# A change to a kernel

A Trainium2 kernel in Tile. Each change is traced through the code before it is run; then its result is given, and at the end why.

## The inputs

From the reference program:

~~~python
kernel_name = 'mk_perceiver_d1_seqx_r4_2cb2ee'
~~~

The reference program's inputs, by name, type and shape:

~~~text
x: float32 [16, 64, 1024]
ctx_4096: float32 [16, 1024, 1024]
L0_xattn_Wq: float32 [1024, 1024]
L0_xattn_Wk: float32 [1024, 256]
L0_xattn_Wv: float32 [1024, 256]
L0_xattn_Wo: float32 [1024, 1024]
L0_attn_wq: float32 [1024, 1024]
L0_attn_bq: float32 [1024]
L0_attn_wk: float32 [1024, 256]
L0_attn_bk: float32 [256]
L0_attn_wv: float32 [1024, 256]
L0_attn_bv: float32 [256]
L0_ffn_w_gate: float32 [2752, 1024]
L0_ffn_w_up: float32 [2752, 1024]
L0_ffn_w_down: float32 [1024, 2752]
L0_ffn_s_gate: float32 [1]
L0_ffn_s_up: float32 [1]
L0_ffn_s_down: float32 [1]
~~~

## The kernel

This version passes the check below. Parts that the changes do not touch are left out, as marked.

~~~python
import math
from contextlib import ExitStack
import numpy as np
import concourse.bass as bass
import concourse.tile as tile
from concourse import bass_isa, mybir
from concourse.masks import make_identity
from concourse._compat import with_exitstack
F32 = mybir.dt.float32
BF = mybir.dt.bfloat16
F8 = mybir.dt.float8e4
AF = mybir.ActivationFunctionType
ALU = mybir.AluOpType
AX = mybir.AxisListType
PSUM = bass.MemoryType.PSUM
DRAM = bass.MemoryType.DRAM
P = 128
DIM = 1024
B = 16
NQ = 64
NK = 1024
NT = B * NQ // P
KC = DIM // P
HD = 32
KVD = 256
INTER = 2752
NCH = 8
CW = INTER // NCH
NIC = (INTER + P - 1) // P
LAST = INTER - (NIC - 1) * P
NW = INTER * DIM
EPS = 1e-5
SCALE = HD ** -0.5
SQRT7 = math.sqrt(7.0)
MAGIC = 12582912.0
ARENA = 201.125
# ... lines 37 to 58 left out
):
    nc = tc.nc
    const = ctx.enter_context(tc.tile_pool(name="const", bufs=1))
    small = ctx.enter_context(tc.tile_pool(name="small", bufs=6))
    arenap = ctx.enter_context(tc.tile_pool(name="arena", bufs=1))
    ps_t = ctx.enter_context(tc.tile_pool(name="ps_t", bufs=1, space=PSUM))
    ps_m = ctx.enter_context(tc.tile_pool(name="ps_m", bufs=1, space=PSUM))
    ps_w_closed = ExitStack()
    ps_w = ps_w_closed.enter_context(tc.tile_pool(name="ps_w", bufs=1, space=PSUM))
    turns = {"t": 0, "m": 0, "four": 0}
    def t_tile(shape, dtype, name, n=None):
        turns["t"] ^= 1
        n = turns["t"] if n is None else n
        return ps_t.tile(shape, dtype, tag=f"t{n}", name=name)
    def m_tile(name):
        turns["m"] ^= 1
        return ps_m.tile([P, 512], F32, tag=f"m{turns['m']}", name=name)
    def four_tile(name):
        turns["four"] = (turns["four"] + 1) % 4
        if turns["four"] < 2:
            return ps_m.tile([P, 512], F32, tag=f"m{turns['four']}", name=name)
        return t_tile([P, 512], F32, name, turns["four"] - 2)
    def bank(n, name):
        if n == 2:
            return t_tile([P, 512], F32, name, 1)
        return ps_m.tile([P, 512], F32, tag=f"m{n}", name=name)
    arena = arenap.tile([P, int(ARENA * 256)], F32, name="arena")
    def place(kb, shape, dtype=F32):
        first, n = round(kb * 256), math.prod(shape) * mybir.dt.size(dtype)
        a = arena[:, first : first + (n + 3) // 4]
        if dtype != F32:
            a = a.bitcast(dtype)
        a = a[:, : math.prod(shape)]
        if len(shape) > 1:
            names = [f"a{i}" for i in range(len(shape))]
            sizes = dict(zip(names[1:], shape[1:]))
            a = a.rearrange(f"p ({' '.join(names)}) -> p {' '.join(names)}", **sizes)
        return a
    class Ring:
        def __init__(self, *kbs):
            self.kbs, self.n = kbs, 0
        def next(self, shape, dtype=F32):
            kb = self.kbs[self.n % len(self.kbs)]
            self.n += 1
            return place(kb, shape, dtype)
    ident = const.tile([P, P], F32, name="ident")
    make_identity(nc, ident)
    ident_b = const.tile([P, P], BF, name="ident_b")
    neg_half = const.tile([P, 1], F32, name="neg_half")
    nc.gpsimd.memset(neg_half, -0.5)
    ones = const.tile([P, HD], F32, name="ones")
    nc.vector.memset(ones, 1.0)
    pick = const.tile([P, 2, HD], F32, name="pick")
# ... lines 112 to 114 left out
    minus = const.tile([P, P], BF, name="minus")
    nc.vector.memset(minus, -1.0)
    bq_sb = const.tile([P, 8], F32, name="bq_sb")
    bk_sb = const.tile([P, 2], F32, name="bk_sb")
    asum = const.tile([P, 3, 2 * NCH], F32, name="asum")
    tot = const.tile([P, 3], F32, name="tot")
    wmean = const.tile([P, 3], F32, name="wmean")
    inverse = const.tile([P, 3], F32, name="inverse")
    magic = const.tile([P, 2], F32, name="magic")
    for i, c in enumerate((MAGIC, -MAGIC)):
        nc.vector.memset(magic[:, i : i + 1], c)
    wscale = const.tile([P, 3], F32, name="wscale")
    beta = const.tile([P, NT], F32, name="beta")
    cgate = const.tile([P, NT], F32, name="cgate")
    cup = const.tile([P, NT], F32, name="cup")
    dram = ctx.enter_context(tc.tile_pool(name="dram", bufs=1, space=DRAM))
    ternary = [
        [dram.tile([P, INTER], F8, name=f"ternary{m}_{c}") for c in range(NCH)] for m in range(2)
    ]
    ternary_d = dram.tile([NCH, P, INTER], F8, name="ternary2")
    ternary.append([ternary_d[c] for c in range(NCH)])
    spilled = [dram.tile([P, DIM], F32, name=f"spilled{t}") for t in range(NT)]
    results = [dram.tile([P, DIM], F32, name=f"results{t}") for t in range(NT - 2)]
    tops2 = [dram.tile([2, 2048], F32, name=f"tops2_{i}") for i in range(2)]
    tops = [dram.tile([1, 1024], F32, name=f"tops{i}") for i in range(2)]
    def layernorm(dst, src, name):
        made = []
        return [
            lambda: made.append(layernorm_scale(src, name)),
            lambda: nc.vector.tensor_scalar(
                dst, src, made[0][0][:, 0:1], made[0][1], ALU.subtract, ALU.mult
            ),
        ]
    def layernorm_scale(src, name):
        stats = small.tile([P, 2, 6], F32, tag="stats", name=f"st_{name}")
        for i in range(2):
            nc.vector.bn_stats(stats[:, i, :], src[:, bass.ts(i, 512)])
        mv = small.tile([P, 2], F32, tag="mv", name=f"mv_{name}")
        nc.vector.bn_aggr(mv, stats.rearrange("p a b -> p (a b)"))
        ve = small.tile([P, 1], F32, tag="ve", name=f"ve_{name}")
        nc.vector.tensor_scalar_add(ve, mv[:, 1:2], EPS)
        rstd = small.tile([P, 1], F32, tag="rstd", name=f"rs_{name}")
        nc.gpsimd.tensor_tensor(rstd, ve, neg_half, ALU.pow)
        return mv, rstd
    early = [place(16 * half, [4, 2, 2, 4, NQ]) for half in range(2)]
    two_tiles = [place(4 * i, [2, 2, 4 * NQ]) for i in range(2)]
    two_outputs = [place(4 * i, [2, 4, 2, NQ]) for i in range(2)]
    outputs = [place(8 + 4 * t if t < 6 else 4 * (t - 6), [2, 4, P]) for t in range(NT)]
    qa = [place(16 * g, [B * 4 * NQ]) for g in range(2)]
    queries = [a.rearrange("p (b r q) -> p b r q", r=4, q=NQ) for a in qa]
# ... lines 165 to 180 left out
    def load_x(dst, t):
        nc.sync.dma_start(dst, x[bass.ts(t, P), :])
    def load(src):
        st = stream.next([KC, 512])
        nc.sync.dma_start(st, src)
        return st
    def load_queries(st, src, engine, pieces):
        n = 4 // pieces
        for i in range(pieces):
            engine.dma_start(st[:, i * n : (i + 1) * n], src[:, i * n : (i + 1) * n])
        return st
    def matmul_steps(out, lhsT, rhs, done, pieces=2):
        made = []
        def piece(i):
            if i == 0:
                made.append(out())
            for k in range(i * KC // pieces, (i + 1) * KC // pieces):
                nc.tensor.matmul(
                    made[0], lhsT=lhsT(k), rhs=rhs(k), start=(k == 0), stop=(k == KC - 1)
                )
            if i == pieces - 1:
                done(made[0])
        return [lambda i=i: piece(i) for i in range(pieces)]
    wkvs = place(96, [KC, 512])
    first = stream.next([KC, 512])
    for k in range(KC):
        nc.sync.dma_start(first[:, k, :], ctxT[0, 0, :, k, :])
        nc.scalar.dma_start(wkvs[:, k, :], wkv[:, k, :])
    nc.scalar.copy(ident_b, ident)
    for t in range(NT // 2):
        load_x(x1[t], t)
    wqs = [load_queries(place(144, [4, KC, P]), wq[0], nc.sync, 2)]
    second = load(ctxT[0, 1])
    wqs.append(load_queries(place(160, [4, KC, P]), wq[1], nc.sync, 1))
    for t in range(NT // 2, NT):
        load_x(x1[t], t)
    for i, s in enumerate((sg, su, sd)):
        nc.sync.dma_start(wscale[:, i : i + 1], s.to_broadcast([P, 1]))
    nc.sync.dma_start(bq_sb, bq)
    nc.sync.dma_start(bk_sb, bk)
    def transposed(dst, xn, name, tile, engines):
        for i in range(2):
            tp = tile(f"{name}_{i}")
            tp = tp.rearrange("p (k q) -> p k q", k=4)
            for k in range(4):
                nc.tensor.transpose(tp[:, k, :], xn[:, bass.ts(i * 4 + k, P)], ident)
            if engines[i] == "act":
                nc.scalar.copy(dst[i], tp)
            else:
                nc.vector.tensor_copy(dst[i], tp)
    def tt_tile(name):
        return t_tile([P, 512], F32, name)
    n1T = [[place(kb + 8 * i, [4, 512]) for i in range(2)] for kb in (48, 64)]
    n1s = x1
    def transpose1(t):
        cols = bass.ts(t % 4, P)
        dst = [a[:, :, cols] for a in n1T[t // 4]]
        transposed(dst, n1s[t], f"n1p_{t}", tt_tile, ("act", "act"))
    def query(half, g, r, xT):
        dst = early[half][:, :, g, :, r, :]
        return matmul_steps(
            lambda: m_tile(f"q_{half}_{g}_{r}"),
            lambda k: wqs[g][:, r, k, :],
            lambda k: xT[k // 4][:, k % 4, :],
            lambda ps: nc.scalar.mul(
                dst, ps.rearrange("p (t b q) -> p t b q", b=2, q=NQ), SCALE
            ),
        )
    ctx_halves = {(0, 0): first, (0, 1): second}
    def load_context(b, h):
        ctx_halves[b, h] = load(ctxT[b, h])
    def project(b):
# ... lines 253 to 255 left out
        def keys(h, g):
            return matmul_steps(
                lambda: m_tile(f"k_{b}_{h}_{g}"),
                lambda k: wkvs[:, k, bass.ts(g, P)],
                lambda k: ctx_halves[b, h][:, k, :],
                lambda ps: nc.scalar.copy(kT[:, g, bass.ts(h, 512)], ps),
            )
        def values(h, kt):
            ps = m_tile(f"v_{b}_{h}_{kt}")
            for k in range(KC):
                nc.tensor.matmul(
                    ps[:, :KVD],
                    lhsT=ctx_halves[b, h][:, k, bass.ts(kt, P)],
                    rhs=wkvs[:, k, KVD:],
                    start=(k == 0),
                    stop=(k == KC - 1),
                )
            nc.scalar.copy(v[:, h * 4 + kt, :], ps[:, :KVD])
# ... lines 274 to 277 left out
    def weight_sums():
        b11, b21 = (wkvs[:, 4 * i : 4 * i + 4, 0:P] for i in range(2))
        b12, b22 = (wkvs[:, 4 * i : 4 * i + 4, P : 2 * P] for i in range(2))
        s, t, z7, z4 = (w_sums[:, i] for i in range(4))
        nc.vector.tensor_tensor(s, b11, b12, ALU.subtract)
        nc.vector.tensor_tensor(z7, b12, b22, ALU.subtract)
        nc.vector.tensor_tensor(t, b22, s, ALU.add)
        nc.vector.tensor_tensor(z4, b21, t, ALU.subtract)
    def quarter(b, h, i):
        return ctxT[b, h, :, 4 * i : 4 * i + 4, :]
    def begin_chain(b):
        nc.sync.dma_start(chained, quarter(b, 1, 0))
    def begin_pair(b):
        nc.sync.dma_start(paired, quarter(b, 1, 0))
    def add_to_chain(b, h, i):
        nc.gpsimd.dma_start(chained, quarter(b, h, i), accum_op=ALU.add)
    def add_to_pair(b):
        nc.gpsimd.dma_start(paired, quarter(b, 0, 0), accum_op=ALU.add)
    later = []
    def project_fast(b):
# ... lines 298 to 300 left out
        held = {}
# ... lines 302 to 309 left out
            def piece(i):
                if i == 0 and first:
                    held[n] = bank(n, f"{name}_{b}")
                for k in (2 * i, 2 * i + 1):
                    nc.tensor.matmul(
                        held[n],
                        lhsT=weights[:, k, :],
                        rhs=what()[:, k, :],
                        start=(first and k == 0),
                        stop=(k == 3),
                        skip_group_check=not first,
                    )
                if i == 1:
                    done(held[n])
            return [lambda: piece(0), lambda: piece(1)]
        def values(h, kts, n):
            def piece(i):
                if i == 0:
                    held[n] = bank(n, f"v_{b}_{h}_{kts[0]}")
                at, half = divmod(i, 2)
                for k in range(4 * half, 4 * half + 4):
                    nc.tensor.matmul(
                        held[n][:, bass.ts(at, KVD)],
                        lhsT=ctx_halves[b, h][:, k, bass.ts(kts[at], P)],
                        rhs=wkvs[:, k, KVD:],
                        start=(k == 0),
                        stop=(k == KC - 1),
                    )
                if i == 2 * len(kts) - 1:
                    nc.scalar.copy(
                        v[:, h * 4 + kts[0] : h * 4 + kts[-1] + 1, :],
                        held[n].rearrange("p (k c) -> p k c", c=KVD)[:, : len(kts)],
                    )
            return [lambda i=i: piece(i) for i in range(2 * len(kts))]
        def copy(out):
            return lambda ps: nc.scalar.copy(out, ps)
        def after_z7(ps):
            nc.vector.tensor_tensor(k21, ps, k12, ALU.subtract)
            nc.gpsimd.tensor_tensor(k22, k21, k22, ALU.subtract)
        z5 = product("z5", z_bank, s, lambda: chained, copy(k22))
        p1 = product("p1", x_bank, b11, lambda: whole(0, 0), copy(k12))
# ... lines 351 to 369 left out
    def project_first(kT, v):
        keys = [m_tile(f"k_first_{g}") for g in range(2)]
        vs = [ps_w.tile([P, 2, 2, 256], F32, tag=f"w{h}", name=f"v_first_{h}") for h in range(2)]
        for k in range(KC):
            for g in range(2):
                nc.tensor.matmul(
# ... lines 376 to 378 left out
                    start=(k == 0),
                    stop=(k == KC - 1),
                )
            for kt in range(4):
                nc.tensor.matmul(
# ... lines 384 to 386 left out
                    start=(k == 0),
                    stop=(k == KC - 1),
                )
        for g in range(2):
# ... lines 391 to 394 left out
    HALF = INTER // 2
    pieces_of_w = [(m, c) for m in range(3) for c in range(2 * NCH)]
    loaded = []
    def half_of(a, c):
        return a[:, (c % 2) * HALF : (c % 2 + 1) * HALF]
    def weight_source(m, c):
        whole = wd_flat[c // 2] if m == 2 else (wg, wu)[m][c // 2].rearrange("p k o -> p (k o)")
        return half_of(whole, c)
    def load_piece(i):
        if i < 2 * len(pieces_of_w):
            m, c = pieces_of_w[i % len(pieces_of_w)]
            st = ws_ring.next([HALF])
            nc.sync.dma_start(st, weight_source(m, c))
            loaded.append((i, m, c, st))
    def treat_piece():
# ... lines 410 to 412 left out
        if i < len(pieces_of_w):
            nc.scalar.activation(st, st, AF.Abs, accum_out=asum[:, m, c : c + 1])
        else:
            nc.scalar.activation(
                st, st, AF.Identity, scale=inverse[:, m : m + 1], bias=magic[:, 0:1]
# ... lines 418 to 423 left out
    def thresholds():
        nc.vector.tensor_reduce(tot, asum, AX.X, ALU.add)
        nc.gpsimd.partition_all_reduce(wmean, tot, P, bass_isa.ReduceOp.add)
    def thresholds_end():
        nc.vector.tensor_scalar_mul(wmean, wmean, 1.0 / NW)
        nc.vector.tensor_scalar_add(inverse, wmean, EPS)
        nc.vector.reciprocal(inverse, inverse)
        nc.vector.tensor_tensor(wscale, wscale, wmean, ALU.mult)
        for i in range(2):
            load_piece(len(pieces_of_w) + i)
    def in_parts(to, m):
        rest = small.tile([P, 32], F32, tag="rest")
        rest = rest[:, : math.prod(m.shape[1:])].rearrange("p (a b) -> p a b", b=m.shape[2])
        nc.vector.tensor_copy(to[:, :, :, 0], m)
        nc.vector.tensor_tensor(rest, m, to[:, :, :, 0], ALU.subtract)
        nc.vector.tensor_copy(to[:, :, :, 1], rest)
        nc.vector.tensor_tensor(to[:, :, :, 2], rest, to[:, :, :, 1], ALU.subtract)
    class Unit:
        def __init__(self, n, kT, v):
            self.n, self.b, self.g, self.kT, self.v = n, n // 2, n % 2, kT, v
            self.pts = []
        def by_key(self, i):
            ws = [
                ps_w.tile([P, 2, 2, 256], F32, tag=f"w{h}", name=f"t_{self.n}_{i}_{h}")
                for h in range(2)
            ]
            for a in range(2):
                for jj in range(4):
                    rows = bass.ts(jj, HD)
                    nc.tensor.matmul(
                        ws[jj // 2][:, jj % 2, a, :],
                        lhsT=self.kT[rows, self.g, bass.ts(i * 2 + a, P)],
                        rhs=two_tiles[self.b // 2 % 2][rows, self.g, self.b % 2, :],
                        start=True,
                        stop=True,
                    )
            pt = p_ring.next([4, 2, 256])
            self.pts.append(pt)
            for turn in range(2):
                mine, other = turn, 1 - turn
                nc.scalar.copy(pt[:, 2 * mine : 2 * mine + 2], ws[mine])
                m = most[:, bass.ts(other, 512)].rearrange("p (j c) -> p j c", j=2)
                w = ws[other]
                if i == 0:
                    nc.vector.tensor_reduce(m, w.rearrange("p j a c -> p j c a"), AX.X, ALU.max)
                else:
                    for a in range(2):
                        nc.vector.tensor_tensor(m, w[:, :, a], m, ALU.max)
        def reduce(self):
            nc.vector.transpose(blocks, most)
            top = small.tile([P, HD], F32, tag="top", name=f"top_{self.n}")
            nc.vector.tensor_reduce(
                top, blocks.rearrange("p (b k) -> p b k", k=HD), AX.X, ALU.max
            )
            for i in range(4):
                nc.vector.transpose(quarters[0:HD, i, :], top[bass.ts(i, HD), :])
            nc.vector.tensor_reduce(
                turned_top[0:HD], quarters[0:HD].rearrange("p i q -> p q i"), AX.X, ALU.max
            )
        def spread(self):
            row = tops[self.n % 2]
            nc.sync.dma_start(row.rearrange("o (n c) -> (o n) c", n=HD), turned_top[0:HD])
            nc.sync.dma_start(shift_by, tops[self.n % 2].to_broadcast([P, 1024]))
        def exponentials(self, i):
            pt = self.pts[i]
            by = shift_by.rearrange("p (j c) -> p j c", j=4)[:, :, None, :]
            nc.vector.tensor_tensor(pt, pt, by.to_broadcast([P, 4, 2, 256]), ALU.subtract)
            nc.scalar.activation(pt, pt, AF.Exp)
        def sums(self, i):
            pt = self.pts[i]
            if i == 0:
                nc.gpsimd.tensor_tensor(acc, pt[:, :, 0], pt[:, :, 1], ALU.add)
            else:
                for a in range(2):
                    nc.gpsimd.tensor_tensor(acc, acc, pt[:, :, a], ALU.add)
        def values(self, waves):
            if waves[0] == 0:
                self.po = t_tile([P, 512], F32, f"o_{self.n}", 0)
            for i in waves:
                for a in range(2):
                    kt = i * 2 + a
                    for jj in range(4):
                        nc.tensor.matmul(
                            self.po[bass.ts(jj, HD), 0:256],
                            lhsT=self.v[:, kt, bass.ts(self.g * 4 + jj, HD)],
                            rhs=self.pts[i][:, jj, a, :],
                            start=(kt == 0),
                            stop=(kt == 7),
                        )
        def finish(self):
            for jj in range(4):
                nc.tensor.matmul(
                    self.po[bass.ts(jj, HD), 256:512],
                    lhsT=ones,
                    rhs=acc[:, jj, :],
                    start=True,
                    stop=True,
                )
        def quotients(self):
            nc.vector.reciprocal(rs, self.po[:, 256:512])
            view = two_outputs[self.b // 2 % 2][:, self.g]
            split = lambda a: a.rearrange("p (r q) -> p r q", q=NQ)
            if self.b % 2 == 0:
                nc.vector.tensor_tensor(aside[self.g], self.po[:, 0:256], rs, ALU.mult)
            else:
                nc.vector.tensor_tensor(
                    view[:, :, 1, :], split(self.po[:, 0:256]), split(rs), ALU.mult
                )
                nc.gpsimd.tensor_copy(view[:, :, 0, :], split(aside[self.g]))
    wos = []
    def project_out(t, h):
        cols = bass.ts(h, 512)
        return matmul_steps(
            lambda: m_tile(f"wo_{t}_{h}"),
            lambda k: outputs[t][:, k // 4, k % 4, :],
            lambda k: wos[h][:, k, :],
            lambda ps: nc.vector.tensor_tensor(xs[t][:, cols], ps, xs[t][:, cols], ALU.add),
            pieces=4,
        )
# ... lines 543 to 556 left out
    bv_sb = place(192.75, [KVD])
    wkvs2 = place(32, [KC, 512])
    wqs2 = []
    swap = [(i + HD // 2) % HD for i in range(HD)]
    def norm2(t):
        n2s[t] = n2_ring.next([DIM])
        for step in layernorm(n2s[t], xs[t], f"n2_{t}"):
            step()
    def transpose2(t, tile):
        half, tl = t // 4, t % 4
        cols = bass.ts(tl, P)
        transposed([a[:, :, cols] for a in n2T[half]], n2s[t], f"n2p_{t}", tile, ("act", "dve"))
    def rotary(dst, ps, bias):
        split = lambda a: a.rearrange("p (b q) -> p b q", q=NQ)
        cos, sin = (
            rope_sb[:, None, i * NQ : (i + 1) * NQ].to_broadcast([P, 8, NQ]) for i in range(2)
        )
        biased, turned = biased_ring.next([512]), turned_ring.next([512])
        nc.scalar.activation(biased, ps, AF.Identity, bias=bias)
        nc.vector.stream_shuffle(turned, biased, swap)
        nc.vector.tensor_tensor(split(turned), split(turned), sin, ALU.mult)
        nc.gpsimd.tensor_tensor(split(biased), split(biased), cos, ALU.mult)
        nc.gpsimd.tensor_tensor(dst, split(biased), split(turned), ALU.add)
    def project2(half, tile):
        bs = slice(half * 8, half * 8 + 8)
        def chunk(name, dst, w, col, bias):
            return matmul_steps(
                lambda: tile(f"{name}_{half}"),
                lambda k: w(k, col),
                lambda k: n2T[half][k // 4][:, k % 4, :],
                lambda ps: rotary(dst, ps, bias),
            )
        def values(tl):
            ps = tile(f"v2_{half}_{tl}")
            for k in range(KC):
                nc.tensor.matmul(
                    ps[:, :KVD],
                    lhsT=n2T[half][k // 4][:, k % 4, bass.ts(tl, P)],
                    rhs=wkvs2[:, k, KVD:],
                    start=(k == 0),
                    stop=(k == KC - 1),
                )
            nc.vector.tensor_tensor(v2[:, half * 4 + tl, :], ps[:, :KVD], bv_sb, ALU.add)
# ... lines 600 to 613 left out
                )
        return steps
    class Tile2:
        def __init__(self, t, w):
            self.t, self.w = t, w
        def by_key(self):
            t = self.t
            s = self.w.rearrange("p j (g c) -> p j g c", g=2)
            for g in range(2):
                for b2 in range(2):
                    for jj in range(4):
                        rows = bass.ts(jj, HD)
                        b = 2 * t + b2
                        nc.tensor.matmul(
                            s[bass.ts(b2, NQ), jj, g, :],
                            lhsT=kT2[rows, g, b, :],
                            rhs=qa[g][rows, bass.ts(b, 256)],
                            start=True,
                            stop=True,
                        )
            self.p = p2_ring.next([4, 2, 256])
            self.flat = self.p.rearrange("p j g c -> p (j g c)")
            for i in range(2):
                nc.scalar.copy(
                    self.flat[:, bass.ts(i, 1024)],
                    self.w[:, 2 * i : 2 * i + 2].rearrange("p j c -> p (j c)"),
                )
            self.top = small.tile([P, 2 * HD], F32, tag="top2", name=f"top2_{t}")
        def maxima(self, i):
            cols = bass.ts(i, 1024)
            nc.vector.transpose(blocks2[:, cols], self.flat[:, cols])
            nc.vector.tensor_reduce(
                self.top[:, bass.ts(i, HD)],
                blocks2[:, cols].rearrange("p (b k) -> p b k", k=HD),
                AX.X,
                ALU.max,
            )
        def row(self):
            for q in range(4):
                for i in range(2):
                    nc.vector.transpose(
                        quarters2[0:HD, q // 2 * 2 + i, q % 2, :],
                        self.top[bass.ts(q, HD), bass.ts(i, HD)],
                    )
            nc.vector.tensor_reduce(
                turned2[0:HD], quarters2[0:HD].rearrange("p n q c -> p n c q"), AX.X, ALU.max
            )
            rows = tops2[self.t % 2]
            nc.sync.dma_start(
                rows.rearrange("b (i p c) -> p (b i) c", i=2, c=HD), turned2[0:HD]
            )
            for b2 in range(2):
                nc.sync.dma_start(
                    shift2[bass.ts(b2, NQ)], rows[b2 : b2 + 1].to_broadcast([NQ, 2048])
                )
        def subtract(self):
            nc.vector.tensor_tensor(self.flat, self.flat, shift2, ALU.subtract)
        def exponentials(self):
            nc.scalar.activation(self.flat, self.flat, AF.Exp, scale=SCALE)
        def values(self):
            t, p, w = self.t, self.p, self.w
            for g in range(2):
                for jj in range(4):
                    for b2 in range(2):
                        rows = bass.ts(b2, NQ)
                        nc.tensor.matmul(
                            w[bass.ts(jj, HD), b2, bass.ts(g, 256)],
                            lhsT=v2[rows, t, bass.ts(g * 4 + jj, HD)],
                            rhs=p[rows, jj, g, :],
                            start=True,
                            stop=True,
                        )
            for g in range(2):
                for jj in range(4):
                    for b2 in range(2):
                        rows = bass.ts(b2, NQ)
                        nc.tensor.matmul(
                            w[bass.ts(jj, HD), 2 + b2, 0:256],
                            lhsT=pick[rows, g, :],
                            rhs=p[rows, jj, g, :],
                            start=(g == 0),
                            stop=(g == 1),
                        )
            for b2 in range(2):
                nc.scalar.copy(
                    oS[:, :, :, b2, :], w[:, b2].rearrange("p (g r q) -> p g r q", g=2, q=NQ)
                )
            nc.scalar.copy(
                sS.rearrange("p r b q -> p b r q"),
                w[:, 2:4, 0:256].rearrange("p b (r q) -> p b r q", q=NQ),
            )
        def finish(self):
            t, w = self.t, self.w
            flat = lambda a: a.rearrange("p b q -> p (b q)")
            for r in range(4):
                nc.tensor.transpose(w[:, 2, bass.ts(r, P)], flat(sS[:, r]), ident)
            for g in range(2):
                for r in range(4):
                    nc.tensor.transpose(w[:, g, bass.ts(r, P)], flat(oS[:, g, r]), ident)
            rt = small.tile([P, 4, 4, 2], F32, tag="rt", name=f"rt_{t}")
            nc.vector.reciprocal(
                rt, w[:, 2].rearrange("p (r j c) -> p r j c", r=4, j=4)[:, :, :, 0:2]
            )
            done = oS.rearrange("p g r b q -> p g (r b q)")
            for g in range(2):
                nc.vector.tensor_tensor(
                    done[:, g].rearrange("p (j r d) -> p r j d", j=4, r=4),
                    w[:, g].rearrange("p (r j d) -> p r j d", r=4, j=4),
                    rt[:, :, :, g : g + 1].to_broadcast([P, 4, 4, HD]),
                    ALU.mult,
                )
            nc.gpsimd.tensor_tensor(xs[t], xs[t], done.rearrange("p g c -> p (g c)"), ALU.add)
    xn3_at, xq_at = 180, 166
    xqT = [
        place(kb, [KC, P], BF)
        for kb in (176, 178, 193.75, 195.75, 168.5, 170.5, 93.9375, 28)
    ]
    inter = [
        place(kb, [INTER]) for kb in (48, 58.75, 69.5, 80.25, 0, 10.75, 136, 146.75)
    ]
    wb_ring = Ring(32, 34.6875, 37.375, 40.0625, 91.25, 42.75)
    relu_ring = Ring(45.4375, 192.25, 199.625)
    prod_ring = Ring(172.5, 174)
    wds = [place(112 + c if c < 16 else 6 + c, [DIM], F8) for c in range(NIC)]
    q_ring = Ring(157.5, 162.875)
    qT_ring = Ring(48, 59)
    xq3 = {}
    wbs = {}
    def quantize(t):
        xn = place(xn3_at, [DIM])
        statistics, normalize = layernorm(xn, xs[t], f"n3_{t}")
        b = beta[:, t : t + 1]
        rb = small.tile([P, 1], F32, tag="rb", name=f"rb_{t}")
        def magnitude():
            normalize()
            nc.vector.tensor_reduce(b, xn, AX.X, ALU.add, apply_absolute_value=True)
        def scaled():
            nc.vector.tensor_scalar_mul(b, b, 1.0 / DIM)
            nc.vector.tensor_scalar_add(rb, b, EPS)
            nc.vector.reciprocal(rb, rb)
            nc.vector.tensor_scalar(xn, xn, SQRT7, rb, ALU.mult, ALU.mult)
        def rounded():
            nc.vector.tensor_scalar(xn, xn, -8.0, 7.0, ALU.max, ALU.min)
            xq3[t] = place(xq_at, [DIM], BF)
            nc.vector.tensor_scalar(xq3[t], xn, MAGIC, MAGIC, ALU.add, ALU.subtract)
            nc.gpsimd.tensor_tensor(cgate[:, t : t + 1], b, wscale[:, 0:1], ALU.mult)
            nc.gpsimd.tensor_tensor(cup[:, t : t + 1], b, wscale[:, 1:2], ALU.mult)
        return [statistics, magnitude, scaled, rounded]
    def transpose3(t):
        tp = t_tile([P, KC, P], BF, f"xqp_{t}")
        for k in range(KC):
            nc.tensor.transpose(tp[:, k, :], xq3[t][:, bass.ts(k, P)], ident_b)
        nc.scalar.copy(xqT[t], tp)
    def fetch(n):
        wbs[n] = []
        for i in range(2):
            q = wb_ring.next([KC, CW], F8)
            queue = nc.sync if n < 3 else nc.gpsimd
            queue.dma_start(q.rearrange("p k o -> p (k o)"), ternary[i][n % NCH])
            wbs[n].append(q)
    def gate_up(n, t, banks, scalar=False):
        c = n % NCH
        relu, prod = relu_ring.next([CW]), prod_ring.next([CW])
        for i in range(2):
            ps = banks(i)
            for k in range(KC):
                nc.tensor.matmul(
                    ps[:, :CW],
                    lhsT=xqT[t][:, k, :],
                    rhs=wbs[n][i][:, k, :],
                    start=(k == 0),
                    stop=(k == KC - 1),
                )
            if i == 0:
                nc.scalar.activation(relu, ps[:, :CW], AF.Relu, scale=cgate[:, t : t + 1])
        if scalar:
            nc.scalar.activation(prod, ps[:, :CW], AF.Copy, scale=cup[:, t : t + 1])
            nc.scalar.activation(relu, relu, AF.Square)
            nc.gpsimd.tensor_tensor(inter[t][:, bass.ts(c, CW)], prod, relu, ALU.mult)
            return
        nc.vector.scalar_tensor_tensor(
            prod, ps[:, :CW], cup[:, t : t + 1], relu, ALU.mult, ALU.mult
        )
        nc.gpsimd.tensor_tensor(inter[t][:, bass.ts(c, CW)], prod, relu, ALU.mult)
    cos_down, q8, qTs = {}, {}, {}
    def quantize8(t):
        gamma = small.tile([P, 1], F32, tag="gamma", name=f"gamma_{t}")
        rg = small.tile([P, 1], F32, tag="rg", name=f"rg_{t}")
        def magnitude():
            nc.vector.tensor_reduce(gamma, inter[t], AX.X, ALU.max, apply_absolute_value=True)
            nc.vector.tensor_scalar_add(rg, gamma, EPS)
            nc.vector.reciprocal(rg, rg)
        def scale():
            nc.vector.tensor_scalar(inter[t], inter[t], 127.0, rg, ALU.mult, ALU.mult)
        def rounded():
            q8[t] = q_ring.next([INTER], BF)
            nc.vector.tensor_scalar(q8[t], inter[t], MAGIC, MAGIC, ALU.add, ALU.subtract)
            co = small.tile([P, 1], F32, tag="co", name=f"co_{t}")
            nc.vector.tensor_scalar(co, gamma, 1.0 / 127.0, wscale[:, 2:3], ALU.mult, ALU.mult)
            cos_down[t] = co
        return [magnitude, scale, rounded]
    def fetch_down():
        wd_rows = ternary_d.rearrange("c p f -> (c p f)").rearrange("(i h) -> i h", h=DIM)
        nc.gpsimd.memset(wds[NIC - 1][LAST:], 0.0)
        for c0, c1 in ((0, 16), (16, NIC - 1)):
            nc.sync.dma_start(
                place(112 if c0 == 0 else 22, [c1 - c0, DIM], F8),
                wd_rows[c0 * P : c1 * P].rearrange("(c p) h -> p c h", p=P),
            )
        nc.sync.dma_start(wds[NIC - 1][:LAST], wd_rows[(NIC - 1) * P :])
    def transpose8(t):
        def piece(c0):
            if c0 == 0:
                qTs[t] = qT_ring.next([NIC, P], BF)
                nc.gpsimd.memset(qTs[t][LAST:, NIC - 1, :], 0.0)
            q, qT = q8[t], qTs[t]
            n = min(8, NIC - c0)
            tp = t_tile([P, 8, P], BF, f"qp_{t}_{c0}")
            full = n if c0 + n < NIC else n - 1
            for c in range(full):
                nc.tensor.transpose(tp[:, c, :], q[:, bass.ts(c0 + c, P)], ident_b)
            if full < n:
                nc.tensor.transpose(tp[:LAST, full, :], q[:, (NIC - 1) * P :], ident_b)
            nc.scalar.copy(qT[:, c0 : c0 + full, :], tp[:, :full, :])
            if full < n:
                nc.scalar.copy(qT[:LAST, NIC - 1, :], tp[:LAST, full, :])
        return [lambda c0=c0: piece(c0) for c0 in range(0, NIC, 8)]
    def down(t, h, inside=None):
        cols = bass.ts(h, 512)
        ps = m_tile(f"d_{t}_{h}")
        for c in range(NIC):
            nc.tensor.matmul(
                ps,
                lhsT=qTs[t][:, c, :],
                rhs=wds[c][:, cols],
                start=(c == 0),
                stop=(c == NIC - 1),
            )
            if inside and c == NIC // 2:
                inside()
        nc.vector.scalar_tensor_tensor(
            xs[t][:, cols], ps, cos_down[t], xs[t][:, cols], ALU.mult, ALU.add
        )
        nc.sync.dma_start(out[bass.ts(t, P), cols], xs[t][:, cols])
    fillers = []
    def fill(n=1):
        for _ in range(n):
            if fillers:
                fillers.pop(0)()
    with tc.manual_schedule():
        kT, v, key_steps, value_steps = project(0)
        project_first(kT, v)
        norms = [layernorm(n1s[t], x1[t], f"n1_{t}") for t in range(NT)]
        for t in range(NT + 1):
            if t < NT:
                norms[t][0]()
            if t:
                norms[t - 1][1]()
        for i in range(2):
            load_piece(i)
        for t in range(NT // 2):
            key_steps[1][t]()
            transpose1(t)
        unit, last = Unit(0, kT, v), None
        for half in range(2):
            for g in range(2):
                for r in range(4):
                    for step in query(half, g, r, n1T[half]):
                        step()
                    if half == 0 and g == 1:
                        transpose1(4 + r)
                    if half == 1 and r % 2 == 0:
                        unit.by_key(2 * g + r // 2)
                    treat_piece()
                    if half == 1 and g == 1 and r == 2:
                        unit.reduce()
            for t in (2, 3) if half == 0 else ():
                nc.sync.dma_start(spilled[t], place(4 * t, [DIM]))
        unit.spread()
        load_context(1, 0)
        for t in range(4, NT):
            nc.sync.dma_start(spilled[t], place(4 * t, [DIM]))
        fillers += value_steps[1]
        tiles = [(kT, v)]
        for n in range(2 * B):
            b = n // 2
            if n % 2 == 0:
                fill(len(fillers))
                if b == 0:
                    load_context(1, 1)
                    kT, v, key_steps, value_steps = project(1)
                    for h in range(2):
                        for step in key_steps[h] + value_steps[h]:
                            fillers += [step, lambda: None]
                elif b + 1 < B:
                    kT, v, steps = project_fast(b + 1)
                    fillers += steps
                if b + 1 < B:
                    tiles.append((kT, v))
                else:
                    for t in range(4):
                        load_x(xs[t], t)
# ... lines 916 to 918 left out
                    for t in (0, 1):
                        for h in range(2):
                            fillers += project_out(t, h)
            following = Unit(n + 1, *tiles[(n + 1) // 2]) if n + 1 < 2 * B else None
            for i in range(4):
                if following:
                    following.by_key(i)
                    if i == 3:
                        following.reduce()
                if following and i == 3:
                    following.spread()
                if n == 8 and i < 2:
                    (thresholds, thresholds_end)[i]()
                if i == 2 and n == 2 * B - 3:
                    wos.append(load(wo[0]))
                if i == 1 and n == 2 * B - 2:
                    nc.sync.dma_start(wkvs2, wkv2)
                fast, odd = 1 <= b < B - 1, n % 2
                if not odd and fast:
                    if i == 2:
                        load_context(b + 1, 1)
                if odd and b + 2 < B:
                    if i == 1:
                        begin_chain(b + 2)
                    if i == 2:
                        load_context(b + 2, 0)
                        begin_pair(b + 2)
                if n == 1 and i == 1:
                    weight_sums()
                t = n // 4 - 1
                if n % 4 == 0 and 0 <= t < NT - 2:
                    if i == 2:
                        nc.sync.dma_start(results[t], place(4 * (t % 2), [DIM]))
                    if i == 3:
                        nc.sync.dma_start(place(4 * (t % 2), [DIM]), spilled[t + 2])
                if n == 2 * B - 3 and i == 2:
                    for t in (4, 5, 0, 1, 2, 3):
                        nc.sync.dma_start(outputs[t].rearrange("p g r c -> p (g r c)"), results[t])
                fill(2)
                if i == 0 and not odd and fast:
                    add_to_chain(b + 1, 0, 0)
                if i < 3 and (n < 8 or i % 2 == 0 and (n, i) != (8, 0) or odd and i == 1):
                    treat_piece()
                held_back = not odd and fast
                if i in (1, 2) and following:
                    unit.exponentials(2 * i - 2)
                    if i == 1 or not held_back:
                        unit.sums(2 * i - 2)
                if i == 1 and not odd and fast:
                    add_to_pair(b + 1)
                if i == 1 and not following:
                    unit.exponentials(1)
                    unit.sums(1)
                fill(1 if i == 0 and fast else 2)
                if n < 8 and i == 0:
                    treat_piece()
                if i == 2 and held_back:
                    add_to_chain(b + 1, 0, 1)
                    unit.sums(1)
                    unit.sums(2)
                if i == 1 and odd and b + 2 < B:
                    add_to_chain(b + 2, 1, 1)
                if last and i == 0:
                    last.values((2, 3))
                    last.finish()
                if i == 0 and not following:
                    unit.exponentials(0)
                    unit.sums(0)
                if i in (1, 2) and following:
                    unit.exponentials(2 * i - 1)
                    if i == 2 or not held_back:
                        unit.sums(2 * i - 1)
                while later:
                    later.pop(0)()
                if last and i == 1:
                    last.quotients()
                if i == 1 and not following:
                    for e in (2, 3):
                        unit.exponentials(e)
                        unit.sums(e)
                if i == 2:
                    unit.values((0, 1))
                if i == 3 and not following:
                    unit.values((2, 3))
            if n == 2 * B - 4:
                for t in (4, 5):
                    load_x(xs[t], t)
            if n == 2 * B - 3:
                wos.append(load(wo[1]))
            if n == 2 * B - 2:
                for t in (6, 7):
                    load_x(xs[t], t)
            last, unit = unit, following
        fill(len(fillers))
        for t in (2, 3):
            for h in range(2):
                fillers += project_out(t, h)
                if t == 2:
                    fillers += [lambda h=h: norm2(h)]
            fillers += [lambda t=t: (transpose2(t - 2, m_tile), norm2(t))]
        fill(9)
        last.finish()
        last.quotients()
        fill(len(fillers))
        for h in range(2):
            fillers += project_out(6, h)
        fillers += [lambda: transpose2(2, m_tile)]
        for h in range(2):
            fillers += project_out(7, h)
        fill(len(fillers))
        transpose2(3, m_tile)
        nc.sync.dma_start(rope_sb, rope)
        nc.sync.dma_start(bv_sb, bv.to_broadcast([P, KVD]))
        for g in range(2):
            wqs2.append(load_queries(stream.next([4, KC, P]), wq2[g], nc.sync, 1))
        for n, step in enumerate(project2(0, m_tile)):
            step()
            if n % 2 == 1 and n < 8:
                norm2(4 + n // 2)
            if n % 2 == 1 and 2 < n < 10:
                transpose2(4 + n // 2 - 1, tt_tile)
        fillers += project2(1, four_tile)
        ps_w_closed.close()
        ps_w2 = ps_w_closed.enter_context(tc.tile_pool(name="ps_w2", bufs=1, space=PSUM))
        w = ps_w2.tile([P, 4, 512], F32, name="w2")
        fill(2)
        two, last = None, None
        for t in range(NT + 1):
            two, last = (Tile2(t, w) if t < NT else None), two
            late = t >= NT // 2
            if t == NT // 2 - 2:
                for n in range(2):
                    fetch(n)
            if t == NT // 2:
                fill(len(fillers))
                fetch(2)
                steps = [(n, tt) for n in range(NCH) for tt in range(NT // 2)]
                steps[:12] = [
                    (n, tt) for tiles in ((0, 1), (2,), (3,)) for n in range(3) for tt in tiles
                ]
                def beside(n, tt):
                    gate_up(n, tt, lambda i: four_tile(f"gu_{n}_{tt}_{i}"), scalar=True)
                    if tt == NT // 2 - 1:
                        fetch(n + 3)
                fillers += [lambda s=s: beside(*s) for s in steps]
            if t == NT // 2:
                fill(2)
            pieces = quantize(t - 1) if last and two else []
            def piece():
                if pieces:
                    pieces.pop(0)()
            if two:
                two.by_key()
                two.maxima(0)
                two.maxima(1)
                two.row()
            fill()
            if t == NT // 2 + 1:
                transpose3(t - 2)
            if last:
                last.exponentials()
            fill()
            if last:
                last.values()
            fill()
            if last:
                last.finish()
            fill()
            if t > 1 and t != NT // 2 + 1:
                transpose3(t - 2)
            for n in range(3):
                if n == 2 and two:
                    two.subtract()
                if n == 2 and two and t <= NT // 2:
                    break
                fill()
                piece()
            while pieces:
                piece()
        fill(len(fillers))
        pieces = quantize(NT - 1)
        steps = [(n, t) for n in range(NCH, 2 * NCH) for t in range(NT // 2, NT)]
        steps[:12] = [s for s in steps[:12] if s[1] < NT - 1] + [s for s in steps[:12] if s[1] == NT - 1]
        beside = {9 + 2 * i: step for i, step in enumerate(sum(map(quantize8, range(4)), []))}
        beside[0] = fetch_down
        for i, piece in enumerate(pieces):
            beside[(1, 2, 4, 5)[i]] = piece
        beside[7] = lambda: transpose3(NT - 1)
        for t in range(2):
            for i, step in enumerate(transpose8(t)):
                beside[14 + 8 * t + 2 * i] = step
            beside[20 + 8 * t] = lambda t=t: (down(t, 0), down(t, 1))
        more = None
        for i, (n, t) in enumerate(steps):
            if i == 2:
                ps_w_closed.close()
                more = ctx.enter_context(tc.tile_pool(name="ps_g", bufs=4, space=PSUM))
            if more:
                gate_up(n, t, lambda j: more.tile([P, 512], F32, tag="g", name=f"g_{n}_{t}_{j}"))
            else:
                gate_up(n, t, lambda j: four_tile(f"gu_{n}_{t}_{j}"))
            if i in beside:
                beside[i]()
            if t == NT - 1 and n + 3 < 2 * NCH:
                fetch(n + 3)
        for step in transpose8(2):
            step()
        for t in range(2, NT):
            if t + 2 < NT:
                for step in quantize8(t + 2):
                    step()
            down(t, 0)
            following = transpose8(t + 1) if t + 1 < NT else []
            for step in following[:2]:
                step()
            down(t, 1, following[2] if following else None)
def _rope_constants():
    inv = np.float32(1.0) / np.float32(10000.0) ** (
        np.arange(0, HD, 2, dtype=np.float32) / np.float32(HD)
    )
    ang = np.arange(NQ, dtype=np.float32)[:, None] * inv.astype(np.float32)[None, :]
    rows = np.arange(P) % (HD // 2)
    sign = np.where(np.arange(P) % HD < HD // 2, -1.0, 1.0).astype(np.float32)
    cos, sin = np.cos(ang).astype(np.float32), np.sin(ang).astype(np.float32)
    return np.concatenate([cos.T[rows], sin.T[rows] * sign[:, None]], axis=1)
def _query_weights(w):
    return w.reshape(KC, P, 2, 4, 4, HD).transpose(2, 1, 4, 0, 3, 5).reshape(2, P, 4, KC, P)
def _kv_weights(wk, wv):
    return np.concatenate([wk, wv], axis=1).reshape(KC, P, 512).transpose(1, 0, 2)
def _up_weights(w):
    return w.reshape(NCH, CW, KC, P).transpose(0, 3, 2, 1)
def kernel(**inputs):
    import concourse.bacc as bacc
    from concourse.bass_utils import run_bass_kernel_spmd
    a = {k: np.asarray(v) for k, v in inputs.items()}
    arrays = {
        "x": a["x"].reshape(B * NQ, DIM),
        "ctxT": a["ctx_4096"].reshape(B, 2, 512, KC, P).transpose(0, 1, 4, 3, 2),
        "wq": _query_weights(a["L0_xattn_Wq"]),
        "wkv": _kv_weights(a["L0_xattn_Wk"], a["L0_xattn_Wv"]),
        "wo": a["L0_xattn_Wo"]
        .reshape(2, 4, 4, HD, 2, 512)
        .transpose(4, 1, 3, 0, 2, 5)
        .reshape(2, P, 8, 512),
        "wq2": _query_weights(a["L0_attn_wq"]),
        "wkv2": _kv_weights(a["L0_attn_wk"], a["L0_attn_wv"]),
        "bq": a["L0_attn_bq"].reshape(2, 4, 4, HD).transpose(1, 3, 0, 2).reshape(P, 8),
        "bk": a["L0_attn_bk"].reshape(2, P).T,
        "bv": a["L0_attn_bv"].reshape(1, KVD),
        "wg": _up_weights(a["L0_ffn_w_gate"]),
        "wu": _up_weights(a["L0_ffn_w_up"]),
        "wd": a["L0_ffn_w_down"].T,
        "sg": a["L0_ffn_s_gate"].reshape(1, 1),
        "su": a["L0_ffn_s_up"].reshape(1, 1),
        "sd": a["L0_ffn_s_down"].reshape(1, 1),
        "rope": _rope_constants(),
    }
    arrays = {f"in_{k}": np.ascontiguousarray(v) for k, v in arrays.items()}
    nc = bacc.Bacc("TRN2", target_bir_lowering=False, num_devices=1)
    args = [
        nc.dram_tensor(k, v.shape, mybir.dt.from_np(v.dtype), kind="ExternalInput").ap()
        for k, v in arrays.items()
    ]
    args.append(nc.dram_tensor("out_0", (B * NQ, DIM), F32, kind="ExternalOutput").ap())
    with tile.TileContext(nc) as tc:
        kernel_body(tc, *args)
    r = run_bass_kernel_spmd(nc, [arrays], core_ids=[0])
    return r.results[0]["out_0"].reshape(B, NQ, DIM)
~~~

## The check

Each version is built for the chip and then run in the instruction-level simulator with its race detector on. The run must end, and the outputs must be finite and agree with the reference within bounds. A version can fail by a data race, a semaphore race, a deadlock, NaN or inf, wrong values, a read of memory that it has not written, or a refusal by the build. The simulator fills memory that was never written with NaN and refuses most reads of bytes that still belong to an earlier tile. Tile gives a tile its slot at its first write; tiles of one tag take their slots in the order in which the code first writes them, while other ready work may be reordered; a deadlock over slots is found when the kernel is built. The race detector takes semaphore waits and drains, with what follows from them, as order. Queue order serves between TensorE's matmuls and transposes, except in the row-tile case below; on another engine it does not order a compute instruction's write after an earlier compute instruction's read, whatever the distance. It also counts as data races, when nothing orders them, two engines on one PSUM bank and 32-partition quadrant, reads included; two matmuls from different row tiles of one tiling mode into one bank and quadrant; and two Pool instructions in which different Q7 cores both read or both write the same 16 partitions, the cores being counted from each operand's start partition. A wait on an engine's compute instruction covers its earlier compute instructions. Most reads of SBUF or PSUM bytes last written under another tensor's name are refused, padding included.

## Change 1, to the kernel above

~~~diff
--- before.py
+++ after.py
@@ -756,14 +756,14 @@
             nc.vector.tensor_scalar(xn, xn, -8.0, 7.0, ALU.max, ALU.min)
             xq3[t] = place(xq_at, [DIM], BF)
             nc.vector.tensor_scalar(xq3[t], xn, MAGIC, MAGIC, ALU.add, ALU.subtract)
-            nc.gpsimd.tensor_tensor(cgate[:, t : t + 1], b, wscale[:, 0:1], ALU.mult)
-            nc.gpsimd.tensor_tensor(cup[:, t : t + 1], b, wscale[:, 1:2], ALU.mult)
         return [statistics, magnitude, scaled, rounded]
     def transpose3(t):
         tp = t_tile([P, KC, P], BF, f"xqp_{t}")
         for k in range(KC):
             nc.tensor.transpose(tp[:, k, :], xq3[t][:, bass.ts(k, P)], ident_b)
         nc.scalar.copy(xqT[t], tp)
+        nc.gpsimd.tensor_tensor(cgate[:, t : t + 1], beta[:, t : t + 1], wscale[:, 0:1], ALU.mult)
+        nc.gpsimd.tensor_tensor(cup[:, t : t + 1], beta[:, t : t + 1], wscale[:, 1:2], ALU.mult)
     def fetch(n):
         wbs[n] = []
         for i in range(2):
@@ -1061,23 +1061,24 @@
                     if tt == NT // 2 - 1:
                         fetch(n + 3)
                 fillers += [lambda s=s: beside(*s) for s in steps]
-            if t == NT // 2:
-                fill(2)
             pieces = quantize(t - 1) if last and two else []
             def piece():
                 if pieces:
                     pieces.pop(0)()
+            if t == NT // 2:
+                last.exponentials()
+                fill(2)
             if two:
                 two.by_key()
                 two.maxima(0)
                 two.maxima(1)
                 two.row()
             fill()
+            if last and t != NT // 2:
+                last.exponentials()
+                fill()
             if t == NT // 2 + 1:
                 transpose3(t - 2)
-            if last:
-                last.exponentials()
-            fill()
             if last:
                 last.values()
             fill()
~~~

### Trace

1. The hunks.
   - Hunk 1 removes the two GpSimd multiplies that write `cgate[:, t]` and `cup[:, t]` from `rounded`.
   - Hunk 1 also adds them at the end of `transpose3`, reading `beta[:, t]` and `wscale`. All are const SBUF tiles.
   - Hunk 2 moves `last.exponentials()` ahead of `fill(2)` at t = 4.
   - Hunk 2 puts the second `fill()` under `if last and t != NT // 2`.
   - Hunk 2 places `transpose3(t - 2)` of t = 5 after that fill. This touches the filler count, tile tags t0/t1 and m0/m1, `p2_ring` data and `xqT`.

2. Is `cgate` written before it is read? `gate_up(n, t)` reads `scale=cgate[:, t : t + 1]` and also `xqT[t]`, and `transpose3(t)` now writes both. `beta[:, t]` is final after `scaled`, and `rounded` still precedes `transpose3`. The operands are [P,1] fp32 in SBUF, legal on GpSimd. What remains is whether each `gate_up` follows its `transpose3`.

3. Gate fillers at t = 4. The order is (0,0),(0,1),(1,0),(1,1),(2,0),(2,1),(0,2),(1,2),(2,2),(0,3)...
   - New t = 4: `fill(2)` runs 0–1, the next fill 2, after values 3, after finish 4, then `transpose3(2)`, then 5 and 6.
   - Step 6 is (0,2), after its transpose.
   - t = 5: fill runs 7, exponentials, fill runs 8 = (2,2), `transpose3(3)`, then 9 = (0,3).
   - The lost fill at t = 4 pays for the later transpose, so this ordering holds.

4. Early `last.exponentials()` at t = 4. Tile2(3) had `two.subtract()` at the end of t = 3, so its `flat` is ready. `by_key` of tile 4 takes another `p2_ring` entry and writes `w`, which exponentials does not touch. The order of subtract, Exp, values is kept.

5. The condition also removes a fill at t = 0, where `last` is None. What do the fillers hold there? `fillers += project2(1, four_tile)`. The assembly of the list is left out. The printed parts give 2 key chunks (`bk_sb` [P,2]) and 8 query chunks (`bq_sb` [P,8]) of two pieces each, and 4 single-step `values(tl)`: 24 steps, 14 PSUM tiles.

6. Fill counts. `fill(2)` before the loop gives 2.
   - Old: t = 0 ran 4 fills plus two in the `for n` loop (break at n = 2), so 6; t = 1 ran 6; 14 at the start of t = 2; four more before `transpose3(0)`, so 18.
   - New: t = 0 runs 5; 13 at the start of t = 2; 17 before `transpose3(0)`.
   - At t = 2, `fetch(0)` and `fetch(1)` write 32–42.75 KB over `wkvs2` (32–48 KB). The passing version therefore has its key and value steps among the first 14, which makes steps 14–23 five query chunks in pairs. Step 13's content is unprinted; if it read `wkvs2`, it would now read fetched bytes.

7. With 17 steps done, step 16 has run and step 17 has not. Step 16 is piece 0 of a query chunk: `made.append(out())` and matmuls k = 0..3 with start at k = 0. Piece 1 and the reader `rotary` come later. Counting chunks back from the end (22–23 is tile 14), steps 16–17 are tile 11.

8. Which tag has tile 11? `turns["four"]` starts at 0 and `four_tile` is first used here, so tile 11 gets 11 mod 4 = 3: `t_tile(..., turns["four"] - 2)`, n = 1, tag t1.

9. Which tag does `transpose3(0)` take? `t_tile` toggles `turns["t"]` on every call.
   - `transpose1`: 8 × 2 calls.
   - Units: 32.
   - `project_fast`: 14 calls of the function, each with an even number of `t_tile` calls (partly left out), so an even total.
   - `transpose2` with `tt_tile`: 4 × 2.
   - Four-tiles 2, 3, 6, 7, 10, 11: six.
   - All even, so the value is 0, toggled to 1: tag t1, in a pool with `bufs=1`.

10. Does the transpose have to wait for piece 1? `xqp_0` needs slot t1 at its first write, `nc.tensor.transpose(tp[:, 0, :], ...)`. The slot is held by tile 11 until `rotary`'s `nc.scalar.activation(biased, ps, ...)` has read it, and that needs matmuls k = 4..7. Those sit in step 17, run by the `fill()` after `transpose3`. Under `tc.manual_schedule()` the code's order is the TensorE order, and the Trainium skill states that MATMULs start and complete in program order. The transposes wait for matmuls queued behind them. In the old count, 18, tile 11 was complete at this point.

11. Remaining place: at t = 3 the last chunk, steps 22–23, also straddles. Steps 19–22 run before `transpose3(1)`, and step 23 follows it. Tile 14 has 14 mod 4 = 2, tag t0. After `transpose3(0)` the toggle is 1; tile 14 flips it to 0, and `transpose3(1)` flips it to 1, tag t1. No clash there.

12. Weighing: the multiplies and the gate ordering hold. The missing fill at t = 0 splits a query chunk across `transpose3(0)` in single-buffered tag t1, a slot cycle that the build should find. Doubt remains over the unseen step list and over whether the builder keeps the written order. The forecast is a deadlock.

Verdict before the run: it deadlocks (chance of passing: 8 in 100).

### Result

The version deadlocked.

~~~text
DeadlockException: Deadlock detected!
Tile xqp_0_7743 (needed by I-7744, InstMatmult from kernel.py::763) is waiting for a slot of tag 't1' of pool 'ps_t' (bufs=1); all of that tag's slots are held by q2_4_1_7738.
If the tiles on a line above must be live at the same time, raise bufs= for their tag or give some of them another tag.
  line 1184, in kernel: with tile.TileContext(nc) as tc:
~~~

## Trying a fix

Steps 5 to 10 found this: `xqp_0_7743`, needed by I-7744 at line 763, waits for tag `t1` of `ps_t` (bufs=1), held by half-finished `q2_4_1_7738`. The repair must restore the fill at t = 0 and keep the one at t = 4 removed.

~~~diff
--- before.py
+++ after.py
@@ -1077,4 +1077,5 @@
             if last and t != NT // 2:
                 last.exponentials()
+            if t != NT // 2:
                 fill()
             if t == NT // 2 + 1:
~~~

The fill no longer needs `last`, so 18 steps again precede `transpose3(0)` and the query chunk in `t1` is complete. The count before the weight fetches is again 14. From t = 4 the order is the one that step 3 checked, and each gate step finishes its own PSUM tiles. The remaining risk is an arena overlap in the later place of the transpose at t = 5. The written order shows none, so a pass is likely. Chance of passing: 91 in 100.

The patched version passed the check.

The run confirms that the restored fill removes the cycle; the patched version was not run on a chip. The patch cures the fault and takes back one part of the change, the dropping of the fill at t = 0. The multiplies, the early exponentials and the missing fill at t = 4 stay, none tested alone. In the cause, "must restore the fill at t = 0" is too strong: completing that chunk before `transpose3(0)` by another filler call would also do.

## Why change 1 failed

A slot of a single-buffered tag goes to a new tile only after the last reader of the old one. If that reader needs matmuls written behind the new tile's first transpose, TensorE's written order closes a cycle. This follows from `bufs=1`, from `tc.manual_schedule()`, which keeps TensorE in the written order, and from `matmul_steps`, which splits this chunk over two fillers. Before the change, the eighteenth step protected these lines by closing the chunk.

On a chip. The build stops while the instructions are being ordered, so no program exists and nothing reaches a chip.

The trace in hindsight. The trace forecast the deadlock, and steps 5 to 10 decided it; they hold. Step 5's 24 steps and step 6's placing of key and value steps rest on the left-out list in `project2`; step 9 rests partly on `project_fast`, and step 4's "another `p2_ring` entry" on an unprinted ring. The message settles the tag and the open chunk. A fifth query chunk starting at step 16 fits eight steps ahead of the queries, so step 13 would be a query piece and step 6's `wkvs2` doubt likely closes. The patched version has 14 steps again at that point.

To carry over. When a change drops or moves a filler call, recount the steps run before each later PSUM tile, first iterations with `last` None included. Check that no matmul chunk split over fillers stays open in the slot that tile will take.
